# A change to a kernel

A Trainium2 kernel in raw Bass. Each change is traced through the code before it is run; then its result is given, and at the end why.

## The inputs

The reference program's inputs, by name, type and shape:

~~~text
x: float32 [4, 512, 512]
ctx_1024: float32 [4, 512, 256]
L0_xattn_in_proj_w: float32 [512, 256]
L0_xattn_conv_w: float32 [512, 4]
L0_xattn_conv_b: float32 [512]
L0_xattn_x_proj_w: float32 [48, 512]
L0_xattn_dt_proj_w: float32 [512, 16]
L0_xattn_dt_proj_b: float32 [512]
L0_xattn_A_log: float32 [512, 16]
L0_xattn_D: float32 [512]
L0_ffn_lut: float32 [16]
L0_ffn_gate_idx: int32 [1376, 512]
L0_ffn_up_idx: int32 [1376, 512]
L0_ffn_down_idx: int32 [512, 1376]
~~~

## The kernel

This version passes the check below. Parts that the changes do not touch are left out, as marked.

~~~python
from contextlib import ExitStack
import concourse.bass as bass
import concourse.mybir as mybir
ALU = mybir.AluOpType
ACT = mybir.ActivationFunctionType
AX = mybir.AxisListType
F32 = mybir.dt.float32
F16 = mybir.dt.float16
I32 = mybir.dt.int32
I16 = mybir.dt.int16
P = 128
EPS = 1e-5
def after(eng, sem, count):
    if isinstance(count, int) and count <= 0:
        return
    eng.wait_ge(sem, count)
def settled(eng, sem):
    eng.sem_inc(sem, 1)
def mamba_ffn(nc, ctx_t, x, win_t, conv_w, conv_b, xproj_t, dt_t, dt_b, a_log, d_skip, lut, idx, out):
    NB, DM, L = ctx_t.shape
    DI = win_t.shape[1]
    DS = a_log.shape[1]
    DR = dt_t.shape[0]
    KC = conv_w.shape[1]
    NX = xproj_t.shape[1]
    NLUT = lut.shape[0]
    HID = x.shape[2]
    F = idx.shape[1]
    INTER = 1376
    KT = HID // P
    ET = DI // P
    KM = DM // P
    LT = L // P
    JT = -(-INTER // P)
    TC = 256
    CT = TC // P
    NCH = NB * L // TC
    UP0 = KT * INTER
    DN0 = 2 * KT * INTER
    PIECES = 8
    PW = F // (NB * PIECES)
    ACT_AFF = 4
    NPAIR = NLUT // 2
    SLOTS = 4
    AHEAD = 2
    GR = 4
    NG = DS // GR
    assert F == NB * PIECES * PW and F == DN0 + JT * HID and L == CT * P * 2
    assert NX == DR + 2 * DS
    def rows(j):
        return min(P, INTER - j * P)
    def dram(name, shape):
        return nc.dram_tensor(name, shape, F32, kind="Internal").ap()
    dd_d = dram("dd_scratch", [NCH, P, 2, ET, TC])
    b_d = dram("b_scratch", [NCH, DS, TC])
    ct_d = dram("ct_scratch", [NCH, P, CT, DS])
    ud_d = dram("ud_scratch", [NCH, CT, P, DI])
    gz_d = dram("gz_scratch", [NCH, CT, P, L])
    ctx = ExitStack()
    with ctx:
        def sem(name):
            return ctx.enter_context(nc.semaphore(name))
        def sb(name, shape, dt=F32):
            return ctx.enter_context(nc.sbuf_tensor(name, shape, dt))
        bank = [ctx.enter_context(nc.psum_tensor(f"bank{i}", [P, 512], F32)) for i in range(8)]
# ... lines 66 to 69 left out
        sc = sb("sc", [P, 8])
        lut_s = sb("lut_s", [P, NLUT])
        lut_d = sb("lut_d", [P, NPAIR])
        half = sb("half", [P, LT])
        out_scale, tanh_scale = sc[:, 0:1], sc[:, 1:2]
        ctxA = ExitStack()
        def sa(name, shape, dt=F32):
            return ctxA.enter_context(nc.sbuf_tensor(name, shape, dt))
        ctx_sb = sa("ctx_sb", [P, KM, L])
        x_sb = sa("x_sb", [P, LT, HID])
        win_sb = sa("win_sb", [P, KM, DI])
        xproj_sb = sa("xproj_sb", [P, ET, NX])
        dt_sb = sa("dt_sb", [DR, DI])
        xdbl_sb = sa("xdbl_sb", [NX, L])
        conv_diag = sa("conv_diag", [P, ET, KC, P])
        d_diag = sa("d_diag", [P, ET, P])
        cw_sb = sa("cw_sb", [P, ET, KC])
        vec = sa("vec", [P, 3, ET])
        cb_half = sa("cb_half", [P, ET])
        xpad = sa("xpad", [P, 2, L + KC - 1])
        v_half = sa("v_half", [P, 2, L])
        v_tanh = sa("v_tanh", [P, 2, L])
        u_sb = sa("u_sb", [P, ET, L])
        e_exp = sa("e_exp", [P, ET, L])
        e_ln = sa("e_ln", [P, ET, L])
        e_relu = sa("e_relu", [P, ET, L])
        ud_st = sa("ud_st", [P, 2, DI])
        gz_st = sa("gz_st", [P, 2, LT, P])
        ct_st = sa("ct_st", [P, LT, DS])
        zn = sa("zn", [P, LT, HID])
        stats = sa("stats", [P, LT, 6])
        mv = sa("mv", [P, LT, 2])
# ... lines 102 to 105 left out
        bits = sa("bits", [P, 3, PW], I16)
        pair = sa("pair", [P, 2, NPAIR, PW])
        lut_in = sa("lut_in", [P, NLUT])
        lut_i = sa("lut_i", [P, 4], I32)
        ctxA.close()
        ctxB = ctx.enter_context(ExitStack())
        def sB(name, shape, dt=F32):
            return ctxB.enter_context(nc.sbuf_tensor(name, shape, dt))
# ... lines 114 to 146 left out
        S = {name: sem(name) for name in names}
# ... lines 148 to 162 left out
        JG = -(-JT // 2)
        @block.sync
        def _(sp):
# ... lines 166 to 175 left out
            def load_ctx(b):
                sp.dma_start(ctx_sb[:], ctx_t[bass.ds(b, 1)].rearrange("a (k p) l -> p (a k) l", p=P))\
                    .then_inc(S["ctx_loaded"], 16)
            def load_x(b):
                sp.dma_start(x_sb[:], x[bass.ds(b, 1)].rearrange("a (s p) h -> p (a s) h", p=P))\
                    .then_inc(S["xa_loaded"], 16)
            def load_idx(b, s):
                sp.dma_start(idx_sb[:, s % 2, :], idx[:, bass.ds(b * (PIECES * PW) + s * PW, PW)])\
                    .then_inc(idx_loaded[s % 2], 16)
            def half_view(d, b, hf):
                return d[bass.ds(b * 2 + hf, 1)]
            def store_ud(b, tts):
                for tt in tts:
                    sp.wait_ge(S["ud_free"], b * LT + tt + 1)
                    settled(sp, S["passed_sp"])
                    sp.dma_start(half_view(ud_d, b, tt // CT)[:, tt % CT].rearrange("a p e -> p (a e)"),
                                 ud_st[:, tt % 2, :]).then_inc(ud_stored[tt % 2], 16)
            def store_gz(b, sts):
                for st in sts:
                    sp.wait_ge(S["gz_st_ready"], b * LT + st + 1)
                    settled(sp, S["passed_sp"])
                    for hf in range(2):
                        sp.dma_start(
                            half_view(gz_d, b, hf)[:, :, :, st * P:(st + 1) * P].rearrange("a c p s -> p (a c) s"),
                            gz_st[:, st % 2, hf * CT:(hf + 1) * CT, :]).then_inc(gz_stored[st % 2], 16)
            def store_dd(b, et):
                sp.wait_ge(S["sp_ready"], b * ET + et + 1)
                settled(sp, S["passed_sp"])
                dst = dd_d[bass.ds(b * 2, 2)]
                for i, src in enumerate((e_relu, e_ln)):
                    sp.dma_start(dst[:, :, i, et, :].rearrange("c p t -> p c t"),
                                 src[:, et, :].rearrange("p (c t) -> p c t", t=TC)).then_inc(S["dd_stored"], 16)
# ... lines 208 to 211 left out
            for s in range(2):
                sp.wait_ge(S["cast_ready"], s + 1)
                load_idx(0, s + 2)
            def batch(b, last=False):
                for s in range(PIECES):
                    if not (last and s + 4 >= PIECES):
                        sp.wait_ge(S["cast_ready"], b * PIECES + s + 3)
                        settled(sp, S["passed_sp"])
                        load_idx(b, s + 4)
                    if s == 0 and not last:
                        sp.wait_ge(S["xp_ready"], b * ET + ET)
                        settled(sp, S["passed_sp"])
                        load_ctx(b + 1)
                    if s == 1:
                        sp.wait_ge(S["xdbl_sb_ready"], b + 1)
                        settled(sp, S["passed_sp"])
                        sp.dma_start(b_d[bass.ds(b * 2, 2)].rearrange("c n t -> n c t"),
                                     xdbl_sb[DR:DR + DS, :].rearrange("n (c t) -> n c t", t=TC))\
                            .then_inc(S["b_stored"], 16)
                    if s == 2:
                        if not last:
                            sp.wait_ge(S["zn_ready"], b * LT + LT)
                            settled(sp, S["passed_sp"])
                            load_x(b + 1)
                        sp.wait_ge(S["ct_ready"], b + 1)
                        settled(sp, S["passed_sp"])
                        for hf in range(2):
                            sp.dma_start(half_view(ct_d, b, hf).rearrange("a p c n -> p (a c) n"),
                                         ct_st[:, hf * CT:(hf + 1) * CT, :]).then_inc(S["ct_stored"], 16)
                    if s == 4:
                        store_ud(b, (0, 1))
                    if s == 5:
                        store_ud(b, (2, 3))
                        store_dd(b, 0)
                    if s == 6:
                        store_gz(b, (0, 1))
                        store_dd(b, 1)
                    if s == 7:
                        store_gz(b, (2, 3))
                        store_dd(b, 2)
                        store_dd(b, 3)
# ... lines 253 to 263 left out
            def load_dd(c, par):
                sp.dma_start(dd[:, par], dd_d[bass.ds(c, 1)].rearrange("a p k t l -> p (a k) t l"))\
                    .then_inc(dd_loaded[par], 16)
                sp.dma_start(ct[:, par], ct_d[bass.ds(c, 1)].rearrange("a p c n -> p (a c) n"))\
                    .then_inc(dd_loaded[par], 16)
            def load_b(c, g):
                sp.dma_start(b_rows[:, g % 2],
                             b_d[bass.ds(c, 1), g * GR:(g + 1) * GR, :].partition_broadcast(P)
                             .rearrange("p a n t -> p (a n) t")).then_inc(b_loaded[g % 2], 16)
            def load_init(c):
                sp.dma_start(init[:], ud_d[bass.ds(c, 1)].rearrange("a c p e -> p (a c) e"))\
                    .then_inc(S["init_loaded"], 16)
            def load_end(c):
                sp.dma_start(gz[:], gz_d[bass.ds(c, 1)].rearrange("a c p e -> p (a c) e"))\
                    .then_inc(S["gz_loaded"], 16)
                sp.dma_start(x_in[:], x.rearrange("b (v c p) h -> (b v) p c h", p=P, c=CT)[bass.ds(c, 1)]
                             .rearrange("a p c h -> p (a c) h")).then_inc(S["x_loaded"], 16)
# ... lines 281 to 285 left out
            def store(f):
                for tt in range(CT):
                    sp.wait_ge(S["out_ready"], CT + f * CT + tt + 1)
                    settled(sp, S["passed_sp"])
                    sp.dma_start(out.rearrange("b (v c p) h -> (b v c) p h", p=P, c=CT)[bass.ds(f * CT + tt, 1)]
                                 .rearrange("a p h -> p (a h)"), out_sb[:, tt, :]).then_inc(out_stored[tt], 16)
# ... lines 292 to 325 left out
            chunk(NCH - 1, 1, more=False)
            store(NCH - 2)
            store(NCH - 1)
            for tt in range(CT):
                sp.wait_ge(out_stored[tt], 16 + NCH * 16)
        @block.gpsimd
        def _(pool):
            pool.memset(ident[:], 0.0).then_inc(S["ident_zero"], 1)
            pool.memset(half[:], -0.5).then_inc(S["half_ready"], 1)
            for i in range(2):
                pool.memset(xpad[:, i, 0:KC - 1], 0.0).then_inc(S["pad_zero"], 1)
            pool.wait_ge(S["ident_zero"], 1)
            pool.affine_select(out=ident[:], in_=ident[:], compare_op=ALU.not_equal, fill=1.0, base=0,
                               pattern=[[-1, P]], channel_multiplier=1).then_inc(S["ident_ready"], 1)
            pool.wait_ge(S["half_ready"], 1)
            pool.wait_ge(S["setup"], 1)
            def piece(b, s):
                pool.wait_ge(S["bit0_ready"], b * PIECES + s + 1)
                after(pool, S["level"], b * PIECES + s - 1)
                for j in range(ACT_AFF, NPAIR):
                    settled(pool, S["passed_pool"])
                    pool.tensor_scalar(pair[:, s % 2, j, :], bit0[:, s % 2, :], lut_d[:, j:j + 1],
                                       lut_s[:, 2 * j:2 * j + 1], ALU.mult, ALU.add).then_inc(S["pairs_pool"], 1)
            def low_part(b, s):
                pool.wait_ge(S["whi_ready"], b * PIECES + s + 1)
                cols = bass.ds(b * (PIECES * PW) + s * PW, PW)
                pool.tensor_tensor(w_lo[:, cols], pair[:, s % 2, 0, :], w_hi[:, cols], ALU.subtract)\
                    .then_inc(S["wlo_ready"], 1)
            def z_scales(b):
                pool.wait_ge(S["zstat"], b * 6 + 6)
                after(pool, S["zn_ready"], b * LT)
                pool.tensor_tensor(zsc[:, 2, :], zsc[:, 0, :], half[:], ALU.pow).then_inc(S["zpow"], 1)
                pool.wait_ge(S["zpow"], b * 2 + 1)
                settled(pool, S["passed_pool"])
                pool.tensor_scalar(zsc[:, 3, :], zsc[:, 2, :], 0.5, 1.0, ALU.mult, ALU.mult)\
                    .then_inc(S["zpow"], 1)
            def z_half(b):
                pool.wait_ge(S["zpow"], b * 2 + 2)
                after(pool, S["gzt_ready"], b * LT)
                for st in range(LT):
                    settled(pool, S["passed_pool"])
                    pool.tensor_scalar(zn[:, st, :], x_sb[:, st, :], zsc[:, 1, st:st + 1], zsc[:, 3, st:st + 1],
                                       ALU.add, ALU.mult).then_inc(S["zn_ready"], 1)
            def delta(b, et):
                pool.wait_ge(S["lnt_ready"], b * ET + et + 1)
                pool.tensor_tensor(e_relu[:, et, :], e_ln[:, et, :], e_relu[:, et, :], ALU.add)\
                    .then_inc(S["delta_ready"], 1)
                pool.wait_ge(S["delta_ready"], b * ET + et + 1)
                pool.tensor_tensor(e_ln[:, et, :], e_relu[:, et, :], u_sb[:, et, :], ALU.mult)\
                    .then_inc(S["sp_ready"], 1)
            def batch(b, last=False):
                for s in range(PIECES):
                    if s or not isinstance(b, int) or b:
                        low_part(b, s - 1)
                    if not (last and s == PIECES - 1):
                        piece(b, s + 1)
                    if s == 0:
                        z_scales(b)
                    if s == 1:
                        z_half(b)
                    if s >= 4:
                        delta(b, s - 4)
# ... lines 388 to 396 left out
            def state(c, par, n):
                if n == 0:
                    pool.wait_ge(dd_loaded[par], c * 16 + (32 if par == 0 else 16))
                if n % GR == 0:
                    g = n // GR
# ... lines 402 to 416 left out
            def normal_rows(f, par):
                for tt in range(CT):
                    settled(pool, S["passed_pool"])
                    pool.tensor_scalar(xn[:, tt, :], x1[:, par, tt, :], nsc[:, 1, tt:tt + 1], nsc[:, 3, tt:tt + 1],
                                       ALU.add, ALU.mult).then_inc(S["xn_ready"], 1)
            def gated(f, g):
                two = 2 if g < JT // 2 else 1
                rp = rows(2 * g)
                slot = g % 2
                pool.wait_ge(S["q_ready"], f * JT + 2 * g + two)
                pool.wait_ge(S["us_ready"], f * JT + 2 * g + two)
                pool.tensor_tensor(u_gate[0:rp, slot, 0:two, :], q_gate[0:rp, slot, 0:two, :],
                                   u_gate[0:rp, slot, 0:two, :], ALU.mult).then_inc(S["hs_ready"], 1)
            def gated_low(f, g):
                two = 2 if g < JT // 2 else 1
                rp = rows(2 * g)
                slot = g % 2
                pool.wait_ge(S["hhi_ready"], f * 6 + g + 1)
                if g == 0:
                    after(pool, S["dn_ready"], f * CT)
                pool.tensor_tensor(h_lo[0:rp, 2 * g:2 * g + two, :], u_gate[0:rp, slot, 0:two, :],
                                   h_hi[0:rp, 2 * g:2 * g + two, :], ALU.subtract).then_inc(S["hlo_ready"], 1)
            def ffn(f, par, m):
                if m == 1:
# ... lines 441 to 469 left out
            chunk(NCH, 0, ssm=False, more=False)
            chunk(NCH + 1, 1, ssm=False, more=False, prev=False)
        @block.scalar
        def _(act):
            act.wait_ge(S["vec_loaded"], 80)
            act.activation(neg_a[:], neg_a[:], ACT.Exp).then_inc(S["setup_act"], 1)
            act.mul(cb_half[:], vec[:, 0, :], 0.5).then_inc(S["setup_act"], 1)
            act.wait_ge(S["setup_act"], 2)
            act.mul(neg_a[:], neg_a[:], -1.0).then_inc(S["setup_act"], 1)
            act.wait_ge(S["pad_zero"], 2)
            act.wait_ge(S["setup"], 1)
            act.wait_ge(S["setup_act"], 3)
            def piece(b, s):
                act.wait_ge(S["bit0_ready"], b * PIECES + s + 1)
                after(act, S["level"], b * PIECES + s - 1)
                for j in reversed(range(ACT_AFF)):
                    if j == 0:
                        after(act, S["wlo_ready"], b * PIECES + s - 1)
                    act.activation(pair[:, s % 2, j, :], bit0[:, s % 2, :], ACT.Identity, scale=lut_d[:, j:j + 1],
                                   bias=lut_s[:, 2 * j:2 * j + 1]).then_inc(S["pairs_act"], 1)
            def narrow(b, s):
                act.wait_ge(idx_loaded[s % 2], b * (PIECES * 8) + 16 * (s // 2) + 16)
                after(act, S["masks_ready"], b * (3 * PIECES) + 3 * (s - 1))
                act.copy(idx16[:, s % 2, :], idx_sb[:, s % 2, :]).then_inc(S["cast_ready"], 1)
            def high_part(b, s):
                act.wait_ge(S["level"], b * PIECES + s + 1)
                act.copy(w_hi[:, bass.ds(b * (PIECES * PW) + s * PW, PW)], pair[:, s % 2, 0, :])\
                    .then_inc(S["whi_ready"], 1)
            def pad(b, et):
                act.wait_ge(S["xp_ready"], b * ET + et + 1)
                after(act, S["v_ready"], b * ET + max(et - 1, 0))
                act.copy(xpad[:, et % 2, KC - 1:], bank[et % 2][:]).then_inc(S["xpad_ready"], 1)
            def gate_u(b, et):
                act.wait_ge(S["v_ready"], b * ET + et + 1)
                after(act, S["u_ready"], b * ET + max(et - 1, 0))
                if et < 2:
                    after(act, S["gz_ready"], b * LT)
                act.activation(v_half[:, et % 2, :], bank[2 + et % 2][:], ACT.Identity, scale=0.5,
                               bias=cb_half[:, et:et + 1]).then_inc(S["vhalf_ready"], 1)
                act.activation(v_tanh[:, et % 2, :], bank[2 + et % 2][:], ACT.Tanh, scale=0.5,
                               bias=cb_half[:, et:et + 1]).then_inc(S["vhalf_ready"], 1)
            def z_tanh(b, st):
                act.wait_ge(S["zn_ready"], b * LT + st + 1)
                if st < 2:
                    act.wait_ge(S["u_ready"], b * ET + ET)
                else:
                    act.wait_ge(S["gz_ready"], b * LT + st - 1)
                act.activation(v_tanh[:, st % 2, :], zn[:, st, :], ACT.Tanh).then_inc(S["ztanh_ready"], 1)
            def low_rank(b):
                act.wait_ge(S["xdbl_ready"], b + 1)
                after(act, S["b_stored"], b * 16)
                after(act, S["ctt_ready"], b)
                act.copy(xdbl_sb[:], bank[4][0:NX, :]).then_inc(S["xdbl_sb_ready"], 1)
            def soft(b, et):
                act.wait_ge(S["dt_ready"], b * ET + et + 1)
                if et == 0:
                    after(act, S["sp_ready"], b * ET)
                    after(act, S["dd_stored"], b * (ET * 32))
                act.activation(e_exp[:, et, :], bank[et % 2][:], ACT.Abs, bias=vec[:, 1, et:et + 1])\
                    .then_inc(S["eabs_ready"], 1)
                act.activation(e_relu[:, et, :], bank[et % 2][:], ACT.Relu, bias=vec[:, 1, et:et + 1])\
                    .then_inc(S["erelu_ready"], 1)
                act.wait_ge(S["eabs_ready"], b * ET + et + 1)
                act.activation(e_exp[:, et, :], e_exp[:, et, :], ACT.Exp, scale=-1.0)\
                    .then_inc(S["eexp_ready"], 1)
            def log(b, et):
                act.wait_ge(S["t_ready"], b * ET + et + 1)
                act.activation(e_ln[:, et, :], e_ln[:, et, :], ACT.Ln).then_inc(S["ln_ready"], 1)
            def c_rows(b):
                act.wait_ge(S["ctt_ready"], b + 1)
                after(act, S["ct_stored"], b * 32)
                act.copy(ct_st[:], bank[5][:, 0:LT * NX].rearrange("p (t k) -> p t k", k=NX)[:, :, DR + DS:NX])\
                    .then_inc(S["ct_ready"], 1)
            def ud_out(b, tt):
                act.wait_ge(S["ud_ready"], b * LT + tt + 1)
                after(act, ud_stored[tt % 2], b * 32 + 16 * (tt // 2))
                act.copy(ud_st[:, tt % 2, :], bank[6 + tt % 2][:]).then_inc(S["ud_free"], 1)
            def gz_out(b, st):
                act.wait_ge(S["gzt_ready"], b * LT + st + 1)
                after(act, gz_stored[st % 2], b * 64 + 32 * (st // 2))
                act.copy(gz_st[:, st % 2], bank[6 + st % 2][:].rearrange("p (l s) -> p l s", s=P))\
                    .then_inc(S["gz_st_ready"], 1)
            def batch(b, last=False):
                for s in range(PIECES):
                    if s == 1:
                        low_rank(b)
                    if s or not isinstance(b, int) or b:
                        high_part(b, s - 1)
                    if not (last and s == PIECES - 1):
                        piece(b, s + 1)
                    if not (last and s + 2 >= PIECES):
                        narrow(b, s + 2)
                    if s == 0:
                        gate_u(b, 2)
                        gate_u(b, 3)
                    if s in (1, 2):
                        soft(b, 2 * s - 2)
                        soft(b, 2 * s - 1)
                    if s == 2:
                        c_rows(b)
                    if s == 3:
                        for et in range(ET):
                            log(b, et)
                    if s == 4:
                        ud_out(b, 0)
                        ud_out(b, 1)
                        z_tanh(b, 0)
                        z_tanh(b, 1)
                    if s == 5:
                        ud_out(b, 2)
                        ud_out(b, 3)
                        if not last:
                            pad(b + 1, 0)
                            pad(b + 1, 1)
                        z_tanh(b, 2)
                        z_tanh(b, 3)
                    if s == 6:
                        if not last:
                            pad(b + 1, 2)
                            pad(b + 1, 3)
                        gz_out(b, 0)
                        gz_out(b, 1)
                    if s == 7:
                        gz_out(b, 2)
                        gz_out(b, 3)
                    if s == 7 and not last:
                        gate_u(b + 1, 0)
                        gate_u(b + 1, 1)
            narrow(0, 0)
            narrow(0, 1)
            piece(0, 0)
            for et in range(ET):
                pad(0, et)
            gate_u(0, 0)
            gate_u(0, 1)
            batch(0)
            with act.Fori(1, NB - 1) as b:
                batch(b)
            batch(NB - 1, last=True)
            high_part(NB - 1, PIECES - 1)
            act.wait_ge(S["whi_ready"], NB * PIECES)
            act.sem_inc(S["phase_a"], 1)
            act.wait_ge(S["phase_a"], 4)
            def decay(c, par, n):
                if n == 0:
                    act.wait_ge(dd_loaded[par], c * 16 + (32 if par == 0 else 16))
                for et in range(ET):
                    if et == 0:
                        after(act, S["scan_done"], c * (DS * ET) + (n - SLOTS + 1) * ET)
                    act.activation(dec[:, n % SLOTS, et, :], dd[:, par, 0, et, :], ACT.Exp,
                                   scale=neg_a[:, et, n:n + 1]).then_inc(S["exp_done"], 1)
            def high_x(f):
                for k in range(2):
                    act.wait_ge(S["xnt_ready"], f * 2 + k + 1)
                    if k == 0:
                        after(act, S["gu_ready"], f * JT)
                    act.copy(xt_hi[:, 2 * k:2 * k + 2, :], bank[4 + k][:].rearrange("p (a t) -> p a t", t=TC))\
                        .then_inc(S["xhi_ready"], 1)
            def gate(f, j):
# ... lines 629 to 631 left out
                act.activation(g_tanh[0:r, j % 2, :], bank[4 + j % 2][0:r, 0:TC], ACT.Tanh,
                               scale=tanh_scale[0:r, :]).then_inc(S["gt_ready"], 1)
                if j % 2 == 0:
                    after(act, S["hlo_ready"], f * 6 + max(j // 2 - 1, 0))
                act.activation(u_gate[0:r, (j // 2) % 2, j % 2, :], bank[4 + j % 2][0:r, TC:2 * TC], ACT.Identity,
                               scale=2.0 ** -42).then_inc(S["us_ready"], 1)
            def high_h(f, g):
                two = 2 if g < JT // 2 else 1
                rp = rows(2 * g)
                act.wait_ge(S["hs_ready"], f * 6 + g + 1)
                if g == 0:
                    after(act, S["dn_ready"], f * CT)
                act.copy(h_hi[0:rp, 2 * g:2 * g + two, :], u_gate[0:rp, g % 2, 0:two, :])\
                    .then_inc(S["hhi_ready"], 1)
            def ffn(f, m):
                if m == 3:
                    high_x(f)
                if m > GU0 and m - GU0 - 1 < JT:
                    gate(f, m - GU0 - 1)
                if m >= 8 and m % 2 == 0 and m <= DS:
                    high_h(f, (m - 8) // 2)
                    if m == DS:
                        high_h(f, JG - 1)
# ... lines 655 to 676 left out
        def _(dve):
            step = S["picked"]
            dve.wait_ge(S["lut_loaded"], 16)
            dve.tensor_reduce(sc[:, 2:3], lut_in[:], AX.X, ALU.max, apply_absolute_value=True).then_inc(step, 1)
            dve.wait_ge(step, 1)
            dve.tensor_scalar(sc[:, 3:4], sc[:, 2:3], 1e-12, None, ALU.max).then_inc(step, 1)
            dve.wait_ge(step, 2)
            dve.tensor_scalar(lut_i[:, 0:1], sc[:, 3:4].bitcast(I32), 0x7F800000, None, ALU.bitwise_and)\
                .then_inc(step, 1)
            dve.wait_ge(step, 3)
            dve.tensor_scalar(lut_i[:, 1:2], lut_i[:, 0:1], -1.0, float(0x7F000000), ALU.mult, ALU.add)\
                .then_inc(step, 1)
            dve.wait_ge(step, 4)
            dve.tensor_scalar(lut_s[:], lut_in[:], lut_i[:, 1:2].bitcast(F32), 2.0 ** 10, ALU.mult, ALU.mult)\
                .then_inc(step, 1)
            dve.tensor_scalar(tanh_scale, lut_i[:, 0:1].bitcast(F32), 2.0 ** -19, None, ALU.mult)\
                .then_inc(step, 1)
            dve.tensor_scalar(sc[:, 4:5], lut_i[:, 0:1].bitcast(F32), lut_i[:, 0:1].bitcast(F32), None, ALU.mult)\
                .then_inc(step, 1)
            dve.wait_ge(step, 7)
            dve.tensor_scalar(out_scale, sc[:, 4:5], lut_i[:, 0:1].bitcast(F32), 2.0 ** -5, ALU.mult, ALU.mult)\
                .then_inc(step, 1)
            pairs = lut_s[:].rearrange("p (j two) -> p j two", two=2)
            dve.tensor_tensor(lut_d[:], pairs[:, :, 1], pairs[:, :, 0], ALU.subtract).then_inc(step, 1)
            dve.wait_ge(step, 9)
            dve.sem_inc(S["setup"], 1)
            dve.wait_ge(S["vec_loaded"], 80)
            dve.wait_ge(S["ident_ready"], 1)
            for et in range(ET):
                for k in range(KC):
                    dve.tensor_scalar(conv_diag[:, et, k, :], ident[:], cw_sb[:, et, k:k + 1], None, ALU.mult)\
                        .then_inc(S["setup"], 1)
                dve.tensor_scalar(d_diag[:, et, :], ident[:], vec[:, 2, et:et + 1], None, ALU.mult)\
                    .then_inc(S["setup"], 1)
            def lowest_bit(b, s):
                dve.wait_ge(S["cast_ready"], b * PIECES + s + 1)
                after(dve, S["pairs_act"], b * (PIECES * ACT_AFF) + (s - 1) * ACT_AFF)
                after(dve, S["pairs_pool"], b * (PIECES * (NPAIR - ACT_AFF)) + (s - 1) * (NPAIR - ACT_AFF))
                dve.tensor_scalar(bit0[:, s % 2, :], idx16[:, s % 2, :], 1, None, ALU.bitwise_and)\
                    .then_inc(S["bit0_ready"], 1)
            def mask(b, s, i):
                if i == 2:
                    after(dve, S["level"], b * PIECES + s)
                else:
                    after(dve, S["picked"], b * (2 * PIECES) + (9 + 2 * s + i - 1))
                dve.tensor_scalar(bits[:, i, :], idx16[:, s % 2, :], 2 << i, None, ALU.bitwise_and)\
                    .then_inc(S["masks_ready"], 1)
            def select(b, s, more):
                dve.wait_ge(S["pairs_act"], b * (PIECES * ACT_AFF) + (s + 1) * ACT_AFF)
                dve.wait_ge(S["pairs_pool"], b * (PIECES * (NPAIR - ACT_AFF)) + (s + 1) * (NPAIR - ACT_AFF))
                for i, inc in ((0, S["picked"]), (1, S["picked"]), (2, S["level"])):
                    k = NPAIR >> (i + 1)
                    dst = pair[:, s % 2].rearrange("p (k two r) w -> p k two r w", two=2, r=1 << i)
                    if i:
                        dve.wait_ge(S["picked"], b * (2 * PIECES) + (9 + 2 * s + i))
                    dve.wait_ge(S["masks_ready"], b * (3 * PIECES) + 3 * s + 1 + i)
                    settled(dve, S["passed_dve"])
                    dve.copy_predicated(dst[:, :, 0, 0, :], bits[:, i:i + 1, :].to_broadcast([P, k, PW]),
                                        dst[:, :, 1, 0, :]).then_inc(inc, 1)
                    if i == 0:
                        mask(b, s, 2)
                    elif more:
                        mask(b, s + 1, i - 1)
            def z_stats(b):
                dve.wait_ge(S["xa_loaded"], b * 16 + 16)
                for st in range(LT):
                    dve.bn_stats(stats[:, st, :], x_sb[:, st, :]).then_inc(S["zstat"], 1)
                dve.wait_ge(S["zstat"], b * 6 + 4)
                settled(dve, S["passed_dve"])
                for st in range(LT):
                    m = dve.bn_aggr(mv[:, st, :], stats[:, st, :])
                m.then_inc(S["zsc_ready"], 1)
                dve.wait_ge(S["zsc_ready"], b + 1)
                after(dve, S["zn_ready"], b * LT)
                dve.tensor_scalar(zsc[:, 0, :], mv[:, :, 1], EPS, None, ALU.add).then_inc(S["zstat"], 1)
                dve.tensor_scalar(zsc[:, 1, :], mv[:, :, 0], -1.0, None, ALU.mult).then_inc(S["zstat"], 1)
            def silu_u(b, et):
                dve.wait_ge(S["vhalf_ready"], b * (2 * ET) + 2 * et + 2)
                if et == 0:
                    after(dve, S["sp_ready"], b * ET)
                    after(dve, S["ud_ready"], b * LT)
                dve.scalar_tensor_tensor(u_sb[:, et, :], v_tanh[:, et % 2, :], 1.0, v_half[:, et % 2, :],
                                         ALU.add, ALU.mult).then_inc(S["u_ready"], 1)
            def silu_z(b, st):
                dve.wait_ge(S["ztanh_ready"], b * LT + st + 1)
                dve.scalar_tensor_tensor(zn[:, st, :], v_tanh[:, st % 2, :], 1.0, zn[:, st, :],
                                         ALU.add, ALU.mult).then_inc(S["gz_ready"], 1)
            def lost(b, et):
                dve.wait_ge(S["eexp_ready"], b * ET + et + 1)
                if et == 0:
                    after(dve, S["dd_stored"], b * (ET * 32))
                dve.tensor_scalar(e_ln[:, et, :], e_exp[:, et, :], 1.0, None, ALU.add).then_inc(S["w_ready"], 1)
                dve.wait_ge(S["w_ready"], b * ET + et + 1)
                dve.scalar_tensor_tensor(e_exp[:, et, :], e_ln[:, et, :], 1.0, e_exp[:, et, :],
                                         ALU.subtract, ALU.subtract).then_inc(S["t_ready"], 1)
            def less_lost(b, et):
                dve.wait_ge(S["ln_ready"], b * ET + et + 1)
                dve.tensor_tensor(e_ln[:, et, :], e_ln[:, et, :], e_exp[:, et, :], ALU.subtract)\
                    .then_inc(S["lnt_ready"], 1)
            def batch(b, last=False):
                for s in range(PIECES):
                    more = not (last and s == PIECES - 1)
                    if more:
                        lowest_bit(b, s + 1)
                    if s == 0:
                        silu_u(b, 0)
                        silu_u(b, 1)
                    if s == 3:
                        lost(b, 2)
                        lost(b, 3)
                    if s == 4:
                        less_lost(b, 0)
                        less_lost(b, 1)
                    select(b, s, more)
                    if s == 0:
                        silu_u(b, 2)
                        silu_u(b, 3)
                    if s == 2:
                        lost(b, 0)
                        lost(b, 1)
                    if s == 4:
                        less_lost(b, 2)
                        less_lost(b, 3)
                    if s in (5, 6):
                        silu_z(b, 2 * s - 10)
                        silu_z(b, 2 * s - 9)
                    if s == 7 and not last:
                        z_stats(b + 1)
# ... lines 805 to 813 left out
            dve.wait_ge(S["level"], NB * PIECES)
            dve.wait_ge(S["setup"], 1 + ET * (KC + 1))
            dve.sem_inc(S["phase_a"], 1)
            dve.wait_ge(S["phase_a"], 4)
# ... lines 818 to 845 left out
            def save(c, n):
                dve.wait_ge(S["scan_done"], c * (DS * ET) + (n + 1) * ET)
                dve.tensor_copy(h_last[:, n, :], h[:, n % SLOTS, :, TC - 1]).then_inc(S["hl_saved"], 1)
# ... lines 849 to 868 left out
            def low_x(f):
                for k in range(2):
                    dve.wait_ge(S["xhi_ready"], f * 2 + k + 1)
                    if k == 0:
                        after(dve, S["gu_ready"], f * JT)
                    dve.tensor_tensor(xt_lo[:, 2 * k:2 * k + 2, :], bank[4 + k][:].rearrange("p (a t) -> p a t", t=TC),
                                      xt_hi[:, 2 * k:2 * k + 2, :], ALU.subtract).then_inc(S["xlo_ready"], 1)
            def gate(f, j):
                r = rows(j)
                dve.wait_ge(S["us_ready"], f * JT + j + 1)
                if j % 2 == 0:
                    after(dve, S["hs_ready"], f * 6 + max(j // 2 - 1, 0))
                dve.scalar_tensor_tensor(q_gate[0:r, (j // 2) % 2, j % 2, :], g_tanh[0:r, j % 2, :], 1.0,
                                         bank[4 + j % 2][0:r, 0:TC], ALU.add, ALU.mult).then_inc(S["q_ready"], 1)
            def result(f, par, tt):
                dve.wait_ge(S["dn_ready"], f * CT + tt + 1)
                dve.wait_ge(out_stored[tt], 16 + f * 16)
                dve.scalar_tensor_tensor(out_sb[:, tt, :], bank[6 + tt][:], out_scale, x1[:, par, tt, :],
                                         ALU.mult, ALU.add).then_inc(S["out_ready"], 1)
# ... lines 888 to 920 left out
        def _(pe):
            pe.wait_ge(S["params_loaded"], 48)
            pe.wait_ge(S["ident_ready"], 1)
            pe.wait_ge(S["setup"], 1 + ET * (KC + 1))
            def in_proj(b, et):
                after(pe, S["xpad_ready"], b * ET + max(et - 1, 0))
                if et < 2:
                    after(pe, S["eexp_ready"], b * ET)
                    after(pe, S["erelu_ready"], b * ET)
                for k in range(KM):
                    m = pe.matmul(bank[et % 2][:], win_sb[:, k, et * P:(et + 1) * P], ctx_sb[:, k, :],
                                  start=(k == 0), stop=(k == KM - 1))
                m.then_inc(S["xp_ready"], 1)
            def conv(b, et):
                pe.wait_ge(S["xpad_ready"], b * ET + et + 1)
                after(pe, S["vhalf_ready"], b * (2 * ET) + 2 * max(et - 1, 0))
                for k in range(KC):
                    m = pe.matmul(bank[2 + et % 2][:], conv_diag[:, et, k, :], xpad[:, et % 2, k:k + L],
                                  start=(k == 0), stop=(k == KC - 1))
                m.then_inc(S["v_ready"], 1)
            def low_rank(b):
                after(pe, S["xdbl_sb_ready"], b)
                for et in range(ET):
                    pe.wait_ge(S["u_ready"], b * ET + et + 1)
                    m = pe.matmul(bank[4][0:NX, :], xproj_sb[:, et, :], u_sb[:, et, :],
                                  start=(et == 0), stop=(et == ET - 1))
                m.then_inc(S["xdbl_ready"], 1)
                pe.wait_ge(S["xdbl_sb_ready"], b + 1)
                for et in range(ET):
                    if et >= 2:
                        pe.wait_ge(S["eexp_ready"], b * ET + et - 1)
                        pe.wait_ge(S["erelu_ready"], b * ET + et - 1)
                    else:
                        pe.wait_ge(S["xpad_ready"], b * ET + ET)
                    pe.matmul(bank[et % 2][:], dt_sb[:, et * P:(et + 1) * P], xdbl_sb[0:DR, :],
                              start=True, stop=True).then_inc(S["dt_ready"], 1)
                after(pe, S["ct_ready"], b)
                settled(pe, S["passed_pe"])
                for tt in range(LT):
                    m = pe.transpose(bank[5][:, tt * NX:(tt + 1) * NX], xdbl_sb[:, tt * P:(tt + 1) * P],
                                     ident[0:NX, 0:NX])
                m.then_inc(S["ctt_ready"], 1)
            def skip_part(b, tt):
                if tt < 2:
                    after(pe, S["gz_st_ready"], b * LT)
                else:
                    pe.wait_ge(S["ud_free"], b * LT + tt - 1)
                for et in range(ET):
                    m = pe.matmul(bank[6 + tt % 2][:, et * P:(et + 1) * P], u_sb[:, et, tt * P:(tt + 1) * P],
                                  d_diag[:, et, :], start=True, stop=True)
                m.then_inc(S["ud_ready"], 1)
            def gate_part(b, st):
                pe.wait_ge(S["gz_ready"], b * LT + st + 1)
                if st < 2:
                    pe.wait_ge(S["ud_free"], b * LT + st + 3)
                else:
                    pe.wait_ge(S["gz_st_ready"], b * LT + st - 1)
                for lt in range(LT):
                    m = pe.transpose(bank[6 + st % 2][:, lt * P:(lt + 1) * P], zn[:, st, lt * P:(lt + 1) * P],
                                     ident[:])
                m.then_inc(S["gzt_ready"], 1)
            def batch(b, last=False):
                low_rank(b)
                for tt in range(LT):
                    skip_part(b, tt)
                if not last:
                    pe.wait_ge(S["ctx_loaded"], b * 16 + 32)
                    in_proj(b + 1, 0)
                    in_proj(b + 1, 1)
                    conv(b + 1, 0)
                    conv(b + 1, 1)
                    in_proj(b + 1, 2)
                    in_proj(b + 1, 3)
                for st in range(LT):
                    gate_part(b, st)
                if not last:
                    conv(b + 1, 2)
                    conv(b + 1, 3)
            pe.wait_ge(S["ctx_loaded"], 16)
            in_proj(0, 0)
            in_proj(0, 1)
            conv(0, 0)
            conv(0, 1)
            in_proj(0, 2)
            in_proj(0, 3)
            conv(0, 2)
            conv(0, 3)
            batch(0)
            with pe.Fori(1, NB - 1) as b:
                batch(b)
            batch(NB - 1, last=True)
            pe.wait_ge(S["ud_free"], NB * LT)
            pe.wait_ge(S["gz_st_ready"], NB * LT)
            pe.wait_ge(S["ct_ready"], NB)
            pe.wait_ge(S["eexp_ready"], NB * ET)
            pe.wait_ge(S["gzt_ready"], NB * LT)
            pe.sem_inc(S["phase_a"], 1)
            pe.wait_ge(S["phase_a"], 4)
            def turn(c, n):
                for tt in range(CT):
                    after(pe, S["stt_done"], c * (DS * CT) + (n - 2) * CT + tt + 1)
                    for et in range(ET):
                        if tt == 0:
                            pe.wait_ge(S["scan_done"], c * (DS * ET) + n * ET + et + 1)
                        m = pe.transpose(bank[2 * (n % 2) + tt][:, et * P:(et + 1) * P],
                                         h[:, n % SLOTS, et, tt * P:(tt + 1) * P], ident[:])
                    m.then_inc(S["ht_ready"], 1)
# ... lines 1028 to 1085 left out
def kernel(x, ctx_1024, L0_xattn_in_proj_w, L0_xattn_conv_w, L0_xattn_conv_b, L0_xattn_x_proj_w,
# ... lines 1087 to 1092 left out
    def tiles(a):
        a = np.asarray(a)
        n = -(-a.shape[0] // part)
        full = np.zeros((n * part, a.shape[1]), a.dtype)
        full[:a.shape[0]] = a
        return full.reshape(n, part, a.shape[1]).transpose(1, 0, 2).reshape(part, -1)
    def lay(a):
        return np.ascontiguousarray(np.asarray(a))
# ... lines 1101 to 1116 left out
    args = [nc.dram_tensor(f"in_{k}", a.shape, mybir.dt.from_np(a.dtype), kind="ExternalInput").ap()
            for k, a in arrays.items()]
    out = nc.dram_tensor("out_0", arrays["x"].shape, F32, kind="ExternalOutput").ap()
# ... lines 1120 to 1123 left out
~~~

## The check

Each version is built for the chip and then run in the instruction-level simulator with its race detector on. The run must end, and the outputs must be finite and agree with the reference within bounds. A version can fail by a data race, a semaphore race, a deadlock, NaN or inf, wrong values, a read of memory that it has not written, or a refusal by the build. The simulator fills memory that was never written with NaN and refuses most reads of bytes that still belong to an earlier tile.

## Change 1, to the kernel above

~~~diff
--- before.py
+++ after.py
@@ -39,8 +39,9 @@
     DN0 = 2 * KT * INTER
     PIECES = 8
     PW = F // (NB * PIECES)
-    ACT_AFF = 4
     NPAIR = NLUT // 2
+    ACT_AFF = [4, 3, 3, 3, 3, 4, 4, 4]
+    POOL_AFF = [NPAIR - n for n in ACT_AFF]
     SLOTS = 4
     AHEAD = 2
     GR = 4
@@ -49,6 +50,8 @@
     assert NX == DR + 2 * DS
     def rows(j):
         return min(P, INTER - j * P)
+    def pairs(b, s, share):
+        return b * sum(share) + s // PIECES * sum(share) + sum(share[:s % PIECES])
     def dram(name, shape):
         return nc.dram_tensor(name, shape, F32, kind="Internal").ap()
     dd_d = dram("dd_scratch", [NCH, P, 2, ET, TC])
@@ -86,9 +89,8 @@
         cw_sb = sa("cw_sb", [P, ET, KC])
         vec = sa("vec", [P, 3, ET])
         cb_half = sa("cb_half", [P, ET])
-        xpad = sa("xpad", [P, 2, L + KC - 1])
-        v_half = sa("v_half", [P, 2, L])
-        v_tanh = sa("v_tanh", [P, 2, L])
+        xpad = sa("xpad", [P, ET, L + KC - 1])
+        v_tanh = sa("v_tanh", [P, ET, L])
         u_sb = sa("u_sb", [P, ET, L])
         e_exp = sa("e_exp", [P, ET, L])
         e_ln = sa("e_ln", [P, ET, L])
@@ -332,7 +334,7 @@
         def _(pool):
             pool.memset(ident[:], 0.0).then_inc(S["ident_zero"], 1)
             pool.memset(half[:], -0.5).then_inc(S["half_ready"], 1)
-            for i in range(2):
+            for i in range(ET):
                 pool.memset(xpad[:, i, 0:KC - 1], 0.0).then_inc(S["pad_zero"], 1)
             pool.wait_ge(S["ident_zero"], 1)
             pool.affine_select(out=ident[:], in_=ident[:], compare_op=ALU.not_equal, fill=1.0, base=0,
@@ -342,7 +344,7 @@
             def piece(b, s):
                 pool.wait_ge(S["bit0_ready"], b * PIECES + s + 1)
                 after(pool, S["level"], b * PIECES + s - 1)
-                for j in range(ACT_AFF, NPAIR):
+                for j in range(ACT_AFF[s % PIECES], NPAIR):
                     settled(pool, S["passed_pool"])
                     pool.tensor_scalar(pair[:, s % 2, j, :], bit0[:, s % 2, :], lut_d[:, j:j + 1],
                                        lut_s[:, 2 * j:2 * j + 1], ALU.mult, ALU.add).then_inc(S["pairs_pool"], 1)
@@ -476,13 +478,13 @@
             act.mul(cb_half[:], vec[:, 0, :], 0.5).then_inc(S["setup_act"], 1)
             act.wait_ge(S["setup_act"], 2)
             act.mul(neg_a[:], neg_a[:], -1.0).then_inc(S["setup_act"], 1)
-            act.wait_ge(S["pad_zero"], 2)
+            act.wait_ge(S["pad_zero"], ET)
             act.wait_ge(S["setup"], 1)
             act.wait_ge(S["setup_act"], 3)
             def piece(b, s):
                 act.wait_ge(S["bit0_ready"], b * PIECES + s + 1)
                 after(act, S["level"], b * PIECES + s - 1)
-                for j in reversed(range(ACT_AFF)):
+                for j in reversed(range(ACT_AFF[s % PIECES])):
                     if j == 0:
                         after(act, S["wlo_ready"], b * PIECES + s - 1)
                     act.activation(pair[:, s % 2, j, :], bit0[:, s % 2, :], ACT.Identity, scale=lut_d[:, j:j + 1],
@@ -497,24 +499,20 @@
                     .then_inc(S["whi_ready"], 1)
             def pad(b, et):
                 act.wait_ge(S["xp_ready"], b * ET + et + 1)
-                after(act, S["v_ready"], b * ET + max(et - 1, 0))
-                act.copy(xpad[:, et % 2, KC - 1:], bank[et % 2][:]).then_inc(S["xpad_ready"], 1)
+                after(act, S["v_ready"], b * ET)
+                act.copy(xpad[:, et, KC - 1:], bank[et % 2][:]).then_inc(S["xpad_ready"], 1)
             def gate_u(b, et):
                 act.wait_ge(S["v_ready"], b * ET + et + 1)
-                after(act, S["u_ready"], b * ET + max(et - 1, 0))
-                if et < 2:
-                    after(act, S["gz_ready"], b * LT)
-                act.activation(v_half[:, et % 2, :], bank[2 + et % 2][:], ACT.Identity, scale=0.5,
+                after(act, S["lnt_ready"], b * ET)
+                after(act, S["gz_ready"], b * LT)
+                act.activation(e_exp[:, et, :], bank[2 + et][:], ACT.Identity, scale=0.5,
                                bias=cb_half[:, et:et + 1]).then_inc(S["vhalf_ready"], 1)
-                act.activation(v_tanh[:, et % 2, :], bank[2 + et % 2][:], ACT.Tanh, scale=0.5,
+                act.activation(v_tanh[:, et, :], bank[2 + et][:], ACT.Tanh, scale=0.5,
                                bias=cb_half[:, et:et + 1]).then_inc(S["vhalf_ready"], 1)
             def z_tanh(b, st):
                 act.wait_ge(S["zn_ready"], b * LT + st + 1)
-                if st < 2:
-                    act.wait_ge(S["u_ready"], b * ET + ET)
-                else:
-                    act.wait_ge(S["gz_ready"], b * LT + st - 1)
-                act.activation(v_tanh[:, st % 2, :], zn[:, st, :], ACT.Tanh).then_inc(S["ztanh_ready"], 1)
+                act.wait_ge(S["u_ready"], b * ET + ET)
+                act.activation(v_tanh[:, st, :], zn[:, st, :], ACT.Tanh).then_inc(S["ztanh_ready"], 1)
             def low_rank(b):
                 act.wait_ge(S["xdbl_ready"], b + 1)
                 after(act, S["b_stored"], b * 16)
@@ -523,7 +521,6 @@
             def soft(b, et):
                 act.wait_ge(S["dt_ready"], b * ET + et + 1)
                 if et == 0:
-                    after(act, S["sp_ready"], b * ET)
                     after(act, S["dd_stored"], b * (ET * 32))
                 act.activation(e_exp[:, et, :], bank[et % 2][:], ACT.Abs, bias=vec[:, 1, et:et + 1])\
                     .then_inc(S["eabs_ready"], 1)
@@ -551,8 +548,6 @@
                     .then_inc(S["gz_st_ready"], 1)
             def batch(b, last=False):
                 for s in range(PIECES):
-                    if s == 1:
-                        low_rank(b)
                     if s or not isinstance(b, int) or b:
                         high_part(b, s - 1)
                     if not (last and s == PIECES - 1):
@@ -560,8 +555,9 @@
                     if not (last and s + 2 >= PIECES):
                         narrow(b, s + 2)
                     if s == 0:
-                        gate_u(b, 2)
                         gate_u(b, 3)
+                    if s == 1:
+                        low_rank(b)
                     if s in (1, 2):
                         soft(b, 2 * s - 2)
                         soft(b, 2 * s - 1)
@@ -595,13 +591,14 @@
                     if s == 7 and not last:
                         gate_u(b + 1, 0)
                         gate_u(b + 1, 1)
+                        gate_u(b + 1, 2)
             narrow(0, 0)
             narrow(0, 1)
             piece(0, 0)
             for et in range(ET):
                 pad(0, et)
-            gate_u(0, 0)
-            gate_u(0, 1)
+            for et in range(3):
+                gate_u(0, et)
             batch(0)
             with act.Fori(1, NB - 1) as b:
                 batch(b)
@@ -696,8 +693,8 @@
             dve.wait_ge(step, 7)
             dve.tensor_scalar(out_scale, sc[:, 4:5], lut_i[:, 0:1].bitcast(F32), 2.0 ** -5, ALU.mult, ALU.mult)\
                 .then_inc(step, 1)
-            pairs = lut_s[:].rearrange("p (j two) -> p j two", two=2)
-            dve.tensor_tensor(lut_d[:], pairs[:, :, 1], pairs[:, :, 0], ALU.subtract).then_inc(step, 1)
+            twos = lut_s[:].rearrange("p (j two) -> p j two", two=2)
+            dve.tensor_tensor(lut_d[:], twos[:, :, 1], twos[:, :, 0], ALU.subtract).then_inc(step, 1)
             dve.wait_ge(step, 9)
             dve.sem_inc(S["setup"], 1)
             dve.wait_ge(S["vec_loaded"], 80)
@@ -710,8 +707,8 @@
                     .then_inc(S["setup"], 1)
             def lowest_bit(b, s):
                 dve.wait_ge(S["cast_ready"], b * PIECES + s + 1)
-                after(dve, S["pairs_act"], b * (PIECES * ACT_AFF) + (s - 1) * ACT_AFF)
-                after(dve, S["pairs_pool"], b * (PIECES * (NPAIR - ACT_AFF)) + (s - 1) * (NPAIR - ACT_AFF))
+                after(dve, S["pairs_act"], pairs(b, s - 1, ACT_AFF))
+                after(dve, S["pairs_pool"], pairs(b, s - 1, POOL_AFF))
                 dve.tensor_scalar(bit0[:, s % 2, :], idx16[:, s % 2, :], 1, None, ALU.bitwise_and)\
                     .then_inc(S["bit0_ready"], 1)
             def mask(b, s, i):
@@ -722,8 +719,8 @@
                 dve.tensor_scalar(bits[:, i, :], idx16[:, s % 2, :], 2 << i, None, ALU.bitwise_and)\
                     .then_inc(S["masks_ready"], 1)
             def select(b, s, more):
-                dve.wait_ge(S["pairs_act"], b * (PIECES * ACT_AFF) + (s + 1) * ACT_AFF)
-                dve.wait_ge(S["pairs_pool"], b * (PIECES * (NPAIR - ACT_AFF)) + (s + 1) * (NPAIR - ACT_AFF))
+                dve.wait_ge(S["pairs_act"], pairs(b, s + 1, ACT_AFF))
+                dve.wait_ge(S["pairs_pool"], pairs(b, s + 1, POOL_AFF))
                 for i, inc in ((0, S["picked"]), (1, S["picked"]), (2, S["level"])):
                     k = NPAIR >> (i + 1)
                     dst = pair[:, s % 2].rearrange("p (k two r) w -> p k two r w", two=2, r=1 << i)
@@ -755,11 +752,11 @@
                 if et == 0:
                     after(dve, S["sp_ready"], b * ET)
                     after(dve, S["ud_ready"], b * LT)
-                dve.scalar_tensor_tensor(u_sb[:, et, :], v_tanh[:, et % 2, :], 1.0, v_half[:, et % 2, :],
+                dve.scalar_tensor_tensor(u_sb[:, et, :], v_tanh[:, et, :], 1.0, e_exp[:, et, :],
                                          ALU.add, ALU.mult).then_inc(S["u_ready"], 1)
             def silu_z(b, st):
                 dve.wait_ge(S["ztanh_ready"], b * LT + st + 1)
-                dve.scalar_tensor_tensor(zn[:, st, :], v_tanh[:, st % 2, :], 1.0, zn[:, st, :],
+                dve.scalar_tensor_tensor(zn[:, st, :], v_tanh[:, st, :], 1.0, zn[:, st, :],
                                          ALU.add, ALU.mult).then_inc(S["gz_ready"], 1)
             def lost(b, et):
                 dve.wait_ge(S["eexp_ready"], b * ET + et + 1)
@@ -933,9 +930,9 @@
                 m.then_inc(S["xp_ready"], 1)
             def conv(b, et):
                 pe.wait_ge(S["xpad_ready"], b * ET + et + 1)
-                after(pe, S["vhalf_ready"], b * (2 * ET) + 2 * max(et - 1, 0))
+                after(pe, S["vhalf_ready"], b * (2 * ET))
                 for k in range(KC):
-                    m = pe.matmul(bank[2 + et % 2][:], conv_diag[:, et, k, :], xpad[:, et % 2, k:k + L],
+                    m = pe.matmul(bank[2 + et][:], conv_diag[:, et, k, :], xpad[:, et, k:k + L],
                                   start=(k == 0), stop=(k == KC - 1))
                 m.then_inc(S["v_ready"], 1)
             def low_rank(b):
@@ -987,24 +984,25 @@
                     pe.wait_ge(S["ctx_loaded"], b * 16 + 32)
                     in_proj(b + 1, 0)
                     in_proj(b + 1, 1)
+                    in_proj(b + 1, 2)
+                    in_proj(b + 1, 3)
+                gate_part(b, 0)
+                gate_part(b, 1)
+                if not last:
                     conv(b + 1, 0)
                     conv(b + 1, 1)
-                    in_proj(b + 1, 2)
-                    in_proj(b + 1, 3)
-                for st in range(LT):
-                    gate_part(b, st)
+                gate_part(b, 2)
+                gate_part(b, 3)
                 if not last:
                     conv(b + 1, 2)
                     conv(b + 1, 3)
             pe.wait_ge(S["ctx_loaded"], 16)
             in_proj(0, 0)
             in_proj(0, 1)
-            conv(0, 0)
-            conv(0, 1)
             in_proj(0, 2)
             in_proj(0, 3)
-            conv(0, 2)
-            conv(0, 3)
+            for et in range(ET):
+                conv(0, et)
             batch(0)
             with pe.Fori(1, NB - 1) as b:
                 batch(b)
~~~

### Trace

1. The diff, in order.
- `ACT_AFF` becomes a list summing to 28, `POOL_AFF` its complement, and `pairs()` turns (b, s) into a semaphore count.
- `xpad` and `v_tanh` grow from 2 to ET slots. `v_half` goes.
- Pool: ET pad memsets, and a per-piece `j` range.
- ACT: `pad_zero` count; `piece` range; `pad` on slot `et`; `gate_u` reads `bank[2 + et]` and writes `e_exp` in place of `v_half`, with new waits; `z_tanh` on slot `st`; `soft` loses `sp_ready`; `low_rank` moves later within s = 1; `gate_u(…, 2)` moves earlier.
- DVE: `pairs` renamed `twos`; new counts; silu operands.
- PE: `conv` writes `bank[2 + et]`, and its `vhalf_ready` wait becomes `b * (2 * ET)`; in_proj, conv and gate_part are reordered.

2. Do the pair counts agree with the increments? The mask and select code with k = NPAIR >> (i + 1) and bit masks 1, 2, 4, 8 fits NPAIR = 8. `POOL_AFF` is then [4,5,5,5,5,4,4,4], sum 36. For select(0,0), pairs(0,1) gives ACT 4 and Pool 4, which piece 0 produces. For select(0,4), ACT waits 4+3+3+3+3 = 16 and Pool 24, matching pieces 0 to 4. For select(b,7), s+1 = 8 gives `s // PIECES` = 1, so b*28 + 28. An s of -1 would give -28 + 24 = -4, which `after` skips. piece(b, 8) uses index 0, equal to piece(b+1, 0). The counts match, and `twos` keeps the DVE block from shadowing the outer `pairs`.

3. Are the new slots written before being read? Pool memsets four `xpad` heads, and ACT waits `pad_zero` 4 before the first pad. `pad` writes columns KC-1 onward of slot et, and conv reads the same slot after `xpad_ready` b*ET+et+1. Pad's reuse wait, `v_ready` b*ET, covers all convs of the previous batch. Both are complete. SBUF gains 2*515*4 + 2*512*4 - 2*512*4 = 4120 bytes per partition in phase A; the total cannot be formed because allocations are omitted.

4. Is `e_exp` safe as the half buffer? `gate_u(b, et)` waits `lnt_ready` b*ET, after every `less_lost` of b-1 has read `e_exp`. `soft(b, 0)` overwrites `e_exp[0]` after `dt_ready`, which follows PE's waits on `u_ready` up to b*ET+4, so every silu_u has read its half. The removed `sp_ready` wait protected `e_relu`. The remaining `dd_stored` b*128 counts both DMAs of all four `store_dd` calls, each issued after `sp_ready`, so it implies the removed wait.

5. Does `v_tanh` hold? `z_tanh(b, st)` waits `u_ready` b*ET+ET, after silu_u's last read. `gate_u(b+1, et)` waits `gz_ready` (b+1)*LT, after silu_z's last read. Each slot is closed by those two lines.

6. Does the reorder deadlock? On PE, in_proj(b+1, 2) needs pad(b+1, 0), issued by ACT at s = 5, which needs only in_proj(b+1, 0) and old convs. Pads 2 and 3 at s = 6 need in_proj 2 and 3, now ahead of the gate parts. gz_out(b, 0) follows those pads, and gate_part(b, 0) needs `gz_ready` from silu_z at DVE s = 5, fed by z_tanh at ACT s = 4. gate_part(b, 2) needs gz_out(b, 0). gate_u(b+1, 0..2) at ACT s = 7 needs convs 0, 1 and 2, all of which PE reaches after gate_part(b, 3), itself needing gz_out(b, 1) at s = 6. ACT's `low_rank` now follows piece(b, 2) and narrow(b, 3); those need bit0 and masks from DVE s = 1, whose earlier silu_u(b, 2..3) need only gate_u(b, 2..3) at ACT s = 0 or before. No cycle appears.

7. The banks: conv now uses banks 2, 3, 4 and 5. Bank 4 is also `bank[4][0:NX, :]` in PE's `low_rank`, and bank 5 holds its transposes. For bank 5 before conv(b+1, 3): PE has waited `gz_st_ready` from gz_out, issued on ACT after c_rows at s = 2, and the Trainium skill's PSUM page gives that queue as strict FIFO. For bank 5 in the other direction, PE's transposes come after `u_ready` b*ET+4; silu_u(b, 3) waits `vhalf_ready` 2*3+2 = 8, so gate_u(b, 3) has read it. Bank 4 before conv(b+1, 2) is covered by PE's own wait on `xdbl_sb_ready` b+1.

8. Is bank 4 free when PE's `low_rank(b)` starts? Its lines are `after(pe, S["xdbl_sb_ready"], b)`, then for et = 0 `pe.wait_ge(S["u_ready"], b * ET + et + 1)`, then the start=True matmul into `bank[4][0:NX, :]`. With b = 0 the wait is `u_ready` ≥ 1. That increment is silu_u(0, 0), which waits `vhalf_ready` ≥ 2, the two activations of gate_u(0, 0). The conv output for et = 2 sits in bank 4 until gate_u(0, 2) reads it twice, ending at `vhalf_ready` = 6. Nothing before PE's et = 0 matmul requires 6.

9. Could another wait supply that order? DVE runs lowest_bit(0, 1) before silu_u(0, 0): it needs `cast_ready` 2 and pair counts of 0, all issued on ACT ahead of gate_u. For later b, lowest_bit(b, 1) needs `cast_ready` b*8+2 and pairs(b, 0), from narrow(b-1, 9) and piece(b-1, 8) at ACT s = 7, again ahead of gate_u(b, 0). PE's own conv(b, 3) waits only `vhalf_ready` b*8, the previous batch. The et = 1 matmul needs `u_ready` 2, so vhalf 4, still short of 6; only et = 2 orders it. In the former code the conv banks were 2 and 3, so this conflict is new.

10. Consequence: the PE write to bank 4 (et = 0, then et = 1) is unordered with ACT's Identity and Tanh reads of bank 4 in gate_u(b, 2). They share partitions 0 to NX-1 and all 512 columns. In batches from 1 on, ACT issues gate_u 0, 1, 2 back to back, so DVE can publish `u_ready` for et = 0 while gate_u 1 or 2 runs. If PE wins, et = 2's u would also be built from the partial x_dbl sum.

11. Weighing: the slot changes, counts and queue order close. The unordered pair on bank 4 is present in every batch, whatever the timing, and a race detector should report it ahead of any value comparison. Wrong values are the possible later result. The forecast is a data race between PE's `low_rank` and ACT's `gate_u(b, 2)`.

Verdict before the run: it fails with a data race (chance of passing: 4 in 100).

### Result

The version failed with a data race.

~~~text
PsumBankConflict: PSUM bank conflict (core 0): Activation READ(bank4) and the earlier PE WRITE(bank4) both use PSUM bank 4, partitions 0-31, and nothing orders them: the earlier instruction is PE instruction #26 and engine Activation is only synchronized with PE instructions through #20.
Prior Instruction I-6326 :  PE Matmult wait:S[u_ready]>=2 out=[dt.float32@bank4_set:[[512, 48], [1, 512]]] in=[dt.float32@u_sb_set+512:[[2048, 128], [1, 512]], dt.float32@xproj_sb_set+48:[[192, 128], [1, 48]]] start_tensor_calc=False stop_tensor_calc=False tile_size=(128, 64) tile_position=(0, 0) 
Current Instruction I-2013 : ACT Activation wait:S[v_ready]>=3 out=[dt.float32@e_exp_set+1024:[[2048, 128], [1, 512]]] in=[dt.float32@bank4_set:[[512, 128], [1, 512]], dt.float32@cb_half_set+2:[[4, 128], [1, 1]], 0.5, 0] func=ActivationFunctionType.Identity  update:S[vhalf_ready]++1
~~~

## Trying a fix

Steps 8 to 10 found this: the PE Matmult waiting `u_ready`>=2 is `low_rank(0)`'s et = 1, and the Activation waiting `v_ready`>=3 is `gate_u(0, 2)`'s Identity on bank4. PE must wait for `vhalf_ready` b*8 + 6 before its first bank-4 matmul.

~~~diff
--- before.py
+++ after.py
@@ -938,4 +938,5 @@
             def low_rank(b):
                 after(pe, S["xdbl_sb_ready"], b)
+                pe.wait_ge(S["vhalf_ready"], b * (2 * ET) + 6)
                 for et in range(ET):
                     pe.wait_ge(S["u_ready"], b * ET + et + 1)
~~~

Count b*8 + 6 includes both reads of bank 4 in `gate_u(b, 2)`, so every matmul of `low_rank(b)` follows them. `gate_u(b, 2)` needs only `conv(b, 2)` and work of the batch before, so no cycle arises. The later increments come from ACT after the counted ones. Bank 5 is already ordered by `u_ready` b*4 + 4. The remaining risk is a fault hidden by the first one, likely in SBUF reuse or left-out lines. Chance of passing: 88 in 100.

The patched version passed the check.

The run confirms that this wait orders the conflicting accesses in the simulator; the patched version was not run on a chip. It cures the fault and gives up the overlap of `low_rank(b)`'s first two matmuls with `gate_u(b, 2)`. "needs only `conv(b, 2)` and work of the batch before" leaves out `gate_u(b, 0)`, `gate_u(b, 1)` and the pads of batch b, which precede it on ACT. They wait for the in_proj calls and for convs 0 and 1, which PE issues before `conv(b, 2)`, so the conclusion that no cycle arises stands. "PE must wait" for this count is too strict: by the code `u_ready` b*4 + 3 would also serve, since `silu_u(b, 2)` waits for `vhalf_ready` b*8 + 6; that form was not run.

## Why change 1 failed

Before the change `bank[2 + et % 2]` kept conv in banks 2 and 3, so these lines shared no bank.

The message reports two accesses to one bank and its partitions 0-31 that nothing orders. The Trainium skill's PSUM page gives the rule of the chip: a TensorE write and a ScalarE access to one bank and quadrant at once raise `PSUM_COLLISION`, and readers mostly get wrong data. The output on a chip could be wrong; this version was not run on one.

The trace in hindsight. The forecast was right. Step 8 decided it, together with the counts that step 9 gives for the et = 1 matmul, `u_ready` 2 and so `vhalf_ready` 4, short of 6.

Step 6 is false in "convs 0, 1 and 2, all of which PE reaches after gate_part(b, 3)": convs 0 and 1 stand before `gate_part(b, 2)`, and of the three conv 2 alone follows `gate_part(b, 3)`.

Step 9 is false in "piece(b-1, 8) at ACT s = 7": pairs(b, 0) = b*28 is reached by piece(b-1, 7), issued at s = 6. Its "waits only `vhalf_ready` b*8" omits `xpad_ready` b*4 + 4, which does not depend on `gate_u(b, 2)`.

No conclusion changes. The patched version keeps the new slots, pair counts and reordering and passes, which settles the doubts about space and deadlock for the simulator.

To carry over. When a buffer index widens from `% 2` to a full range over PSUM banks, list every other user of the newly reached banks. Check in both directions that each access of one user is ordered against those of the other, by queue order between TensorE matmuls or transposes of one row tile, or else by a wait, direct or through a chain, whose count includes the last earlier access (on one engine an explicit drain serves too).
